# A change to a kernel

A Trainium2 kernel in Tile for eight cores. Each change is traced through the code before it is run; then its result is given, and at the end why.

## The inputs

From the reference program:

~~~python
kernel_name = 'mk_hybrid_d1_jaxref_r8_b0eea7'
~~~

The reference program's inputs, by name, type and shape, before any split over the cores:

~~~text
L0_attn_a_x: bfloat16 [4, 1024, 128]
L0_attn_a_Wv: bfloat16 [128, 256]
L0_attn_a_bv: bfloat16 [256]
L0_attn_a_Wg: bfloat16 [128, 256]
L0_attn_a_bg: bfloat16 [256]
L0_attn_a_Win: bfloat16 [128, 128]
L0_attn_a_bin_: bfloat16 [128]
L0_attn_a_Wout: bfloat16 [256, 128]
L0_attn_a_bout: bfloat16 [128]
L0_attn_a_g_qq: bfloat16 [128]
L0_attn_a_b_qq: bfloat16 [128]
L0_attn_a_g_qk: bfloat16 [128]
L0_attn_a_b_qk: bfloat16 [128]
L0_attn_a_g_lq: bfloat16 [128]
L0_attn_a_b_lq: bfloat16 [128]
L0_attn_a_g_lk: bfloat16 [128]
L0_attn_a_b_lk: bfloat16 [128]
L0_attn_b_q_w: bfloat16 [16, 64, 128]
L0_attn_b_q_b: bfloat16 [16, 1, 64]
L0_attn_b_k_w: bfloat16 [16, 64, 128]
L0_attn_b_k_b: bfloat16 [16, 1, 64]
L0_attn_b_v_w: bfloat16 [16, 64, 128]
L0_attn_b_v_b: bfloat16 [16, 1, 64]
L0_attn_b_l_w: bfloat16 [128, 1024]
L0_attn_b_l_b: bfloat16 [1, 128]
L0_ffn_Wr: bfloat16 [128, 8]
L0_ffn_W1: bfloat16 [8, 128, 512]
L0_ffn_b1: bfloat16 [8, 512]
L0_ffn_W2: bfloat16 [8, 512, 128]
L0_ffn_b2: bfloat16 [8, 128]
~~~

## The kernel

This version passes the check below.

~~~python
import numpy as np
import ml_dtypes
from concourse import mybir
import concourse.bass as bass
from concourse.libnrt import (
    PhysicalAddress,
    get_dma_mask_from_physical,
    logical_to_physical_core_id,
)
AF = mybir.ActivationFunctionType
ALU = mybir.AluOpType
AX = mybir.AxisListType
BF = mybir.dt.bfloat16
F32 = mybir.dt.float32
U32 = mybir.dt.uint32
POOL = mybir.EngineType.Pool
GROUPS = [list(range(8))]
C_ID, C_US, C_MD, C_ML, C_ONE, C_I8 = 0, 128, 256, 384, 512, 640
C_W = 648
CAP = 160.0
def input_shard_spec():
    return {
        "L0_attn_a_x": (("core_a", "core_b"), "hbm", None),
        "L0_attn_b_q_w": ("hbm", None, None),
        "L0_attn_b_q_b": ("hbm", None, None),
        "L0_attn_b_k_w": ("hbm", None, None),
        "L0_attn_b_k_b": ("hbm", None, None),
        "L0_attn_b_v_w": ("hbm", None, None),
        "L0_attn_b_v_b": ("hbm", None, None),
        "L0_attn_b_l_w": (None, "hbm"),
    }
def _const_table():
    t = np.zeros((128, C_W), np.float32)
    k = np.arange(128)[:, None]
    m = np.arange(128)[None, :]
    t[:, C_ID:C_ID + 128] = k == m
    t[:, C_US:C_US + 128] = k < m
    kt, mt = 4 * (k % 32) + k // 32, 4 * (m % 32) + m // 32
    t[:, C_MD:C_MD + 128] = ((kt // 32 == mt // 32) & (kt <= mt)) / 16.0
    t[:, C_ML:C_ML + 128] = kt // 32 < mt // 32
    t[:, C_ONE:C_ONE + 128] = 1.0
    t[:, C_I8:C_I8 + 8] = np.arange(8)[None, :]
    return t.astype(ml_dtypes.bfloat16)
def _first_engines(mask, n):
    out = 0
    for b in range(16):
        if mask >> b & 1 and n > 0:
            out |= 1 << b
            n -= 1
    assert n == 0
    return out
def _send_pair(tc, cc, sem, moves, n_eng=16):
    for arm in tc.SwitchCoreId([POOL], n=128):
        src = arm.pa.phys
        dst = src ^ 1
        pa = PhysicalAddress.from_phys(dst)
        mask = _first_engines(get_dma_mask_from_physical(src, dst), n_eng)
        o, i = moves(src & 1)
        cc.remote_dma(o, i, remote_sem=sem, pid=pa.pnc, routing_id=arm.pa.rid, dma_engine_mask=mask)
def kernel(tc, ins, outs):
    nc = tc.nc
    I = {k.replace("L0_", ""): v for k, v in ins.items()}
    out = outs[0]
    with (
        tc.sbuf_pool(name="const", bufs=1) as cp,
        tc.sbuf_pool(name="work", bufs=1) as wp,
    ):
        _body(tc, nc, I, out, cp, wp)
PE, ACT, DVE, SP = (mybir.EngineType.PE, mybir.EngineType.Activation, mybir.EngineType.DVE, mybir.EngineType.SP)
def _body(tc, nc, I, out, cp, wp):
    def CT(shape, name, dt=BF):
        return cp.tile(shape, dt, name=name)
    W = {}
    with tc.manual_schedule():
        nc.scalar.preload_act_table_set("natural_log_exp_and_others")
        x = CT([128, 4, 128], "x")
        nc.sync.dma_start(out=x[:], in_=I["attn_a_x"].rearrange("o (p s) d -> p (o s) d", s=4))
        C = CT([128, C_W], "C")
        ctab = nc.inline_tensor(_const_table(), name="ctab")
        nc.sync.dma_start(out=C[:], in_=ctab[:, :])
        win = CT([128, 128], "win")
        nc.sync.dma_start(out=win[:], in_=I["attn_a_Win"][:, :])
        rowa = CT([3, 128], "rowa")
        nc.sync.dma_start(out=rowa[0:1, :], in_=I["attn_a_bin_"].rearrange("(o c) -> o c", o=1))
        wv = CT([128, 256], "wv")
        nc.sync.dma_start(out=wv[:], in_=I["attn_a_Wv"][:, :])
        wg = CT([128, 256], "wg")
        nc.sync.dma_start(out=wg[:], in_=I["attn_a_Wg"][:, :])
        bvb = CT([1, 256], "bvb")
        nc.sync.dma_start(out=bvb[:], in_=I["attn_a_bv"].rearrange("(o c) -> o c", o=1))
        nc.sync.dma_start(out=rowa[1:3, :], in_=I["attn_a_bg"].rearrange("(r c) -> r c", c=128))
        rowb = CT([8, 128], "rowb")
        for r, nm in enumerate(["g_lk", "b_lk", "g_qq", "b_qq", "g_qk", "b_qk", "g_lq", "b_lq"]):
            nc.gpsimd.dma_start(out=rowb[r:r + 1, :], in_=I["attn_a_" + nm].rearrange("(o c) -> o c", o=1))
        rowc = CT([8, 128], "rowc")
        nc.gpsimd.dma_start(out=rowc[0:4, :], in_=I["attn_b_q_b"].rearrange("(a h) o p -> a (o h p)", h=2))
        nc.gpsimd.dma_start(out=rowc[4:8, :], in_=I["attn_b_k_b"].rearrange("(a h) o p -> a (o h p)", h=2))
        boutb = CT([128, 128], "boutb")
        nc.sync.dma_start(out=boutb[:], in_=I["attn_a_bout"].rearrange("(o c) -> o c", o=1).to_broadcast([128, 128]))
        wout = CT([128, 2, 128], "wout")
        nc.sync.dma_start(out=wout[:], in_=I["attn_a_Wout"].rearrange("(c p) d -> p c d", p=128))
        wr = CT([128, 8], "wr")
        nc.sync.dma_start(out=wr[:], in_=I["ffn_Wr"][:, :])
        b1r = CT([8, 512], "b1r")
        nc.sync.dma_start(out=b1r[:], in_=I["ffn_b1"][:, :])
        aw = {}
        for nm in ("q", "k", "v"):
            aw[nm] = CT([128, 4, 128], f"{nm}w")
            nc.sync.dma_start(out=aw[nm][:], in_=I[f"attn_b_{nm}_w"].rearrange("(a h) p d -> (h p) a d", h=2))
        lw = CT([128, 4, 128], "lw")
        nc.sync.dma_start(out=lw[:], in_=I["attn_b_l_w"].rearrange("c (a k) -> c a k", k=128))
        w1 = CT([128, 8, 512], "w1")
        w2 = CT([128, 8, 4, 128], "w2")
        for q in range(4):
            nc.sync.dma_start(out=w1[:, 2 * q:2 * q + 2, :], in_=I["ffn_W1"][2 * q:2 * q + 2].rearrange("e c h -> c e h"))
            nc.sync.dma_start(out=w2[:, 2 * q:2 * q + 2], in_=I["ffn_W2"][2 * q:2 * q + 2].rearrange("e (p k) c -> p e k c", k=4))
        b2blk = CT([32, 4, 128], "b2blk")
        nc.gpsimd.memset(b2blk[:], 0.0)
        for s in range(4):
            nc.sync.dma_start(out=b2blk[8 * s:8 * s + 8, s, :], in_=I["ffn_b2"][:, :])
        vbb = CT([128, 512], "vbb")
        nc.sync.dma_start(out=vbb[:], in_=I["attn_b_v_b"].rearrange("h o p -> o (h p)").to_broadcast([128, 512]))
        lbb = CT([128, 128], "lbb")
        nc.sync.dma_start(out=lbb[:], in_=I["attn_b_l_b"][:, :].to_broadcast([128, 128]))
        kvrecv = CT([128, 256], "kvrecv")
        kvdump = CT([128, 256], "kvdump")
        cntr = [CT([128, 8], f"cntr{i}", F32) for i in range(2)]
        cntd = [CT([128, 8], f"cntd{i}", F32) for i in range(2)]
        xoth = CT([128, 512], "xoth")
        proth = CT([128, 512], "proth")
        gath = CT([128, 8, 512], "gath")
        warm = CT([128, 512], "warm")
        nc.vector.memset(warm[:], 0.0)
        eps = CT([128, 1], "eps", F32)
        nc.vector.memset(eps[:], 1e-5)
        nc.gpsimd.memset(kvrecv[:], 0.0)
        nc.gpsimd.memset(kvdump[:], 0.0)
        for i in range(2):
            nc.gpsimd.memset(cntr[i][:], 0.0)
            nc.gpsimd.memset(cntd[i][:], 0.0)
        nc.vector.memset(gath[:], 0.0)
    shared = [kvrecv[:], kvdump[:], cntr[0][:], cntr[1][:], cntd[0][:], cntd[1][:], xoth[:], proth[:], gath[:]]
    with tc.collective(replica_groups=GROUPS, shared_outs=shared, sems=6) as cc:
        with tc.manual_schedule(engines={PE, ACT, DVE}):
            _compute(tc, nc, out, cp, wp, cc, dict(locals()))
def _compute(tc, nc, out, cp, wp, cc, L):
    x, C, rowa, rowb, rowc, win, wv, wg, bvb, wout, boutb, wr, b1r, w1, w2, b2blk, aw, lw, vbb, lbb = (
        L[k] for k in "x C rowa rowb rowc win wv wg bvb wout boutb wr b1r w1 w2 b2blk aw lw vbb lbb".split())
    kvrecv, kvdump, cntr, cntd, xoth, proth, gath, warm, eps = (
        L[k] for k in "kvrecv kvdump cntr cntd xoth proth gath warm eps".split())
    ident = C[:, C_ID:C_ID + 128]
    ustrict = C[:, C_US:C_US + 128]
    ones = C[:, C_ONE:C_ONE + 128]
    mm = nc.tensor.matmul
    def T(shape, dt, name):
        return wp.tile(shape, dt, name=name)
    def flat(t):
        return t[:].rearrange("p a b -> p (a b)")
    def ln_stats(src, nm):
        st = T([128, 4, 6], F32, "st" + nm)
        mv = T([128, 4, 2], F32, "mv" + nm)
        for s in range(4):
            nc.vector.bn_stats(st[:, s, :], src[:, s, :])
        for s in range(4):
            nc.vector.bn_aggr(mv[:, s, :], st[:, s, :])
        return mv
    def ln_apply(src, mv, nm):
        rs = T([128, 4], F32, "rs" + nm)
        xn = T([128, 4, 128], BF, "xn" + nm)
        nc.scalar.activation(rs[:], mv[:, :, 1], AF.Ln, bias=eps[:])
        nc.scalar.activation(rs[:], rs[:], AF.Exp, scale=-0.5)
        for s in range(4):
            eng = nc.gpsimd if s == 3 else nc.vector
            eng.tensor_scalar(xn[:, s, :], src[:, s, :], mv[:, s, 0:1], rs[:, s:s + 1], op0=ALU.subtract, op1=ALU.mult)
        return xn
    pp_cm = tc.psum_pool(name="ps1", bufs=1)
    pp = pp_cm.__enter__()
    def bank(dt=F32, n=512, tag="b", bufs=6):
        return pp.tile([128, n], dt, name=tag, tag=tag, bufs=bufs)
    def small(dt=F32, n=512):
        return bank(dt, n, "tr", 2)
    def keep_warm(n, small):
        wps = small()
        for _ in range(n):
            mm(wps[:], warm[:, 0:128], warm[:], start=True, stop=True)
    keep_warm(9, small)
    mv1 = ln_stats(x, "1")
    xn1 = ln_apply(x, mv1, "1")
    nc.scalar.preload_act_table_set("silu_and_others")
    cps = small(BF, 64)
    nc.tensor.transpose(cps[:, 0:3], rowa[:], C[0:3, C_ID:C_ID + 3])
    trp = small(BF)
    for s in range(4):
        nc.tensor.transpose(trp[:, s * 128:(s + 1) * 128], xn1[:, s, :], ident)
    cola = cp.tile([128, 3], F32, name="cola")
    xT = T([128, 512], BF, "xT1")
    def tok(ap, t, n=1):
        return ap[:, 128 * t:128 * (t + n)]
    def by_tile(ap):
        return ap.rearrange("c (s t q) -> c t s q", s=4, t=4)
    def by_row(ap):
        return ap.rearrange("c (t s q) -> c t s q", s=4, t=4)
    nc.vector.tensor_copy(by_row(xT[:]), by_tile(trp[:]))
    nc.vector.tensor_copy(cola[:], cps[:, 0:3])
    xsp = bank()
    mm(xsp[:], win[:], xT[:], start=True, stop=True)
    xs = T([128, 512], BF, "xs")
    nc.scalar.activation(xs[:], xsp[:], AF.Silu, bias=cola[:, 0:1])
    v = T([128, 4, 256], BF, "v")
    for h in range(2):
        vp = bank()
        for i in range(2):
            t = 2 * h + i
            mm(vp[:, i * 256:(i + 1) * 256], tok(xT[:], t), wv[:], start=True, stop=False)
            mm(vp[:, i * 256:(i + 1) * 256], ones[0:1, :], bvb[0:1, :], start=False, stop=True)
        nc.scalar.activation(v[:, 2 * h:2 * h + 2, :].rearrange("p a b -> p (a b)"), vp[:], AF.Silu)
    cpb = small(BF, 64)
    nc.tensor.transpose(cpb[:, 0:8], rowb[:], C[0:8, C_ID:C_ID + 8])
    colb = cp.tile([128, 8], F32, name="colb")
    nc.vector.tensor_copy(colb[:], cpb[:, 0:8])
    qk = {}
    for j, nm in enumerate(("lk", "qq", "qk", "lq")):
        qk[nm] = T([128, 512], BF, nm)
        nc.vector.tensor_scalar(qk[nm][:], xs[:], colb[:, 2 * j:2 * j + 1], colb[:, 2 * j + 1:2 * j + 2],
                                op0=ALU.mult, op1=ALU.add)
        if nm == "lk":
            lkp = small(BF)
            for t in range(4):
                nc.tensor.transpose(lkp[:, t * 128:(t + 1) * 128], tok(qk["lk"][:], t), ident)
            lkt = T([128, 512], BF, "lkt")
        if nm == "qq":
            nc.vector.tensor_copy(lkt[:], lkp[:])
    gT = T([128, 2, 512], BF, "gT")
    for e in range(2):
        gp = bank()
        mm(gp[:], wg[:, e * 128:(e + 1) * 128], xT[:], start=True, stop=True)
        nc.scalar.activation(gT[:, e, :], gp[:], AF.Silu, bias=cola[:, 1 + e:2 + e])
    nc.scalar.preload_act_table_set("natural_log_exp_and_others")
    kvp = bank()
    for t in range(4):
        mm(kvp[:, 0:256], lkt[:, t * 128:(t + 1) * 128], v[:, t, :], start=t == 0, stop=t == 3)
    kvs = T([128, 256], BF, "kvs")
    nc.vector.tensor_copy(kvs[:], kvp[:, 0:256])
    _send_pair(tc, cc, cc.sems[0], lambda odd: ((kvdump if odd else kvrecv)[:], kvs[:]))
    cc.wait_inc(cc.sems[0], 16, acquire=[kvrecv[:], kvdump[:]])
    qp = bank()
    lp = bank()
    for t in range(4):
        sl = slice(t * 128, (t + 1) * 128)
        mm(qp[:, sl], tok(qk["qk"][:], t), tok(qk["qq"][:], t), start=True, stop=True)
    for t in range(4):
        sl = slice(t * 128, (t + 1) * 128)
        mm(lp[:, sl], tok(qk["lk"][:], t), tok(qk["lq"][:], t), start=True, stop=True)
    kvt = T([128, 3, 256], BF, "kvt")
    kva = bank()
    for t in range(2):
        mm(kva[:, t * 256:(t + 1) * 256], lkt[:, t * 128:(t + 1) * 128], v[:, t, :], start=True, stop=True)
    kvb = bank()
    mm(kvb[:, 0:256], lkt[:, 256:384], v[:, 2, :], start=True, stop=True)
    md = C[:, C_MD:C_MD + 128].unsqueeze(1).to_broadcast([128, 4, 128])
    ml = C[:, C_ML:C_ML + 128].unsqueeze(1).to_broadcast([128, 4, 128])
    rm = T([128, 4, 128], BF, "rm")
    nc.vector.scalar_tensor_tensor(rm[:], qp[:].rearrange("p (a b) -> p a b", a=4), 0.0, md, op0=ALU.max, op1=ALU.mult)
    lm = T([128, 4, 128], BF, "lm")
    nc.vector.tensor_tensor(lm[:], lp[:].rearrange("p (a b) -> p a b", a=4), ml, op=ALU.mult)
    nc.scalar.activation(kvt[:, 0:2, :].rearrange("p a b -> p (a b)"), kva[:], AF.Copy)
    nc.scalar.activation(kvt[:, 2, :], kvb[:, 0:256], AF.Copy)
    nc.vector.tensor_tensor(rm[:], rm[:], rm[:], op=ALU.mult)
    nc.vector.tensor_tensor(lm[:], rm[:], lm[:], op=ALU.add)
    og = T([128, 2, 512], BF, "og")
    ops = [bank(), bank()]
    for e in range(2):
        es = slice(e * 128, (e + 1) * 128)
        for t in range(4):
            mm(tok(ops[e][:], t), v[:, t, es], lm[:, t, :], start=t == 0, stop=False, skip_group_check=True)
    for e in range(2):
        es = slice(e * 128, (e + 1) * 128)
        for t in range(3):
            mm(tok(ops[e][:], t + 1, 3 - t), kvt[:, t, es], tok(qk["lq"][:], t + 1, 3 - t),
               start=False, stop=False, skip_group_check=True)
        mm(ops[e][:], kvrecv[:, es], qk["lq"][:], start=False, stop=True, skip_group_check=True)
        nc.vector.tensor_tensor(by_tile(og[:, e, :]), by_row(ops[e][:]), by_row(gT[:, e, :]), op=ALU.mult)
    xpb = T([128, 4, 128], F32, "xpb")
    nc.gpsimd.tensor_tensor(xpb[:], x[:], boutb[:].unsqueeze(1).to_broadcast([128, 4, 128]), op=ALU.add)
    x1 = T([128, 4, 128], F32, "x1")
    yps = [bank(), bank()]
    for s in range(4):
        yp = yps[s // 2]
        for e in range(2):
            mm(yp[:, (s % 2) * 128:(s % 2 + 1) * 128], og[:, e, s * 128:(s + 1) * 128], wout[:, e, :], start=e == 0, stop=e == 1)
    for h in range(2):
        nc.vector.tensor_tensor(x1[:, 2 * h:2 * h + 2, :], yps[h][:, 0:256].rearrange("p (a b) -> p a b", a=2),
                                xpb[:, 2 * h:2 * h + 2, :], op=ALU.add)
    wT = {}
    KT = [cp.tile([128, 2, 1024], BF, name=f"KT{i}") for i in range(2)]
    for i in range(2):
        for g in range(2):
            nc.gpsimd.memset(KT[i][64 - 64 * g:128 - 64 * g, g, :], 0.0)
    b1c = cp.tile([128, 4, 8], F32, name="b1c")
    colc = cp.tile([128, 8], F32, name="colc")
    def prep_weights():
        cpc = small(BF, 64)
        nc.tensor.transpose(cpc[:, 0:8], rowc[:], C[0:8, C_ID:C_ID + 8])
        for k in range(4):
            nc.tensor.transpose(cpc[:, 8 + 8 * k:16 + 8 * k], b1r[:, k::4], C[0:8, C_ID:C_ID + 8])
        nc.scalar.activation(colc[:], cpc[:, 0:8], AF.Copy)
        nc.scalar.activation(b1c[:].rearrange("p a b -> p (a b)"), cpc[:, 8:40], AF.Copy)
        for nm in ("q", "k", "v", "l"):
            src = lw if nm == "l" else aw[nm]
            tp = bank(BF)
            for a in range(4):
                nc.tensor.transpose(tp[:, a * 128:(a + 1) * 128], src[:, a, :], ident)
            wT[nm] = T([128, 512], BF, "wT" + nm)
            nc.scalar.activation(wT[nm][:], tp[:], AF.Copy)
    def ffn(xr, nm, sem, cr, cd, outdt, bank, small, prep=None):
        mv = ln_stats(xr, "f" + nm)
        xn = ln_apply(xr, mv, "f" + nm)
        if prep:
            prep()
        else:
            keep_warm(16, small)
        trp = small(BF)
        for s in range(4):
            nc.tensor.transpose(trp[:, s * 128:(s + 1) * 128], xn[:, s, :], ident)
        xT = T([128, 512], BF, "xTf" + nm)
        nc.vector.tensor_copy(xT[:], trp[:])
        lg = small(F32, 32)
        for s in range(4):
            mm(lg[:, s * 8:(s + 1) * 8], xT[:, s * 128:(s + 1) * 128], wr[:], start=True, stop=True)
        hTs = {}
        def l1(e, dve=(3,)):
            hT = wp.tile([128, 4, 512], BF, name="hT", tag="hT", bufs=3)
            hTs[e] = hT
            for k in range(4):
                hp = bank()
                mm(hp[:], w1[:, e, k::4], xT[:], start=True, stop=True)
                if k in dve:
                    nc.vector.tensor_scalar(hT[:, k, :], hp[:], b1c[:, k, e:e + 1], 0.0, op0=ALU.add, op1=ALU.max)
                else:
                    nc.scalar.activation(hT[:, k, :], hp[:], AF.Relu, bias=b1c[:, k, e:e + 1])
        lg3 = lg[:].rearrange("p (s e) -> p s e", s=4)
        t8 = T([128, 4, 8], F32, "t8" + nm)
        ix = T([128, 4, 8], U32, "ix" + nm)
        for s in range(4):
            nc.vector.max(t8[:, s, :], lg3[:, s, :])
        for s in range(4):
            nc.vector.max_index(ix[:, s, :], t8[:, s, :], lg3[:, s, :])
        dd = T([128, 4, 8], F32, "dd" + nm)
        nc.vector.tensor_tensor(dd[:], lg3, t8[:, :, 0:1].to_broadcast([128, 4, 8]), op=ALU.subtract)
        ex = T([128, 4, 8], F32, "ex" + nm)
        ixf = T([128, 4, 2], F32, "ixf" + nm)
        nc.vector.tensor_copy(ixf[:], ix[:, :, 0:2])
        i8 = C[:, C_I8:C_I8 + 8].unsqueeze(1).to_broadcast([128, 4, 8])
        o1 = T([128, 4, 8], BF, "o1" + nm)
        M = T([128, 4, 8], BF, "M" + nm)
        nc.vector.tensor_tensor(o1[:], i8, ixf[:, :, 0:1].to_broadcast([128, 4, 8]), op=ALU.is_equal)
        nc.vector.tensor_tensor(M[:], i8, ixf[:, :, 1:2].to_broadcast([128, 4, 8]), op=ALU.is_equal)
        nc.vector.tensor_tensor(M[:], M[:], o1[:], op=ALU.add)
        ms = T([128, 8], BF, "ms" + nm)
        with nc.allow_low_precision(reason="small integers, exact in bf16"):
            nc.vector.tensor_reduce(ms[:], M[:].rearrange("p s e -> p e s"), op=ALU.add, axis=AX.X)
        l1(0, ())
        nc.scalar.activation(ex[:], dd[:], AF.Exp)
        cnt = small(F32, 64)
        mm(cnt[:, 0:8], ones, ms[:], start=True, stop=True)
        cs = T([128, 8], F32, "cs" + nm)
        nc.vector.tensor_copy(cs[:], cnt[:, 0:8])
        _send_pair(tc, cc, sem, lambda odd: ((cd if odd else cr)[:], cs[:]))
        cc.wait_inc(sem, 16, acquire=[cr[:], cd[:]])
        pos = small(F32, 64)
        for s in range(4):
            mm(pos[:, 8 * s:8 * s + 8], ustrict, ms[:], start=True, stop=s == 0)
            for k in range(s):
                mm(pos[:, 8 * s:8 * s + 8], ident, M[:, k, :], start=False, stop=k == s - 1)
        sm = T([128, 4], F32, "sm" + nm)
        nc.vector.tensor_reduce(sm[:], ex[:], op=ALU.add, axis=AX.X)
        rc = T([128, 4], F32, "rc" + nm)
        nc.vector.reciprocal(rc[:], sm[:])
        Wt = T([128, 4, 8], F32, "W" + nm)
        nc.vector.tensor_tensor(Wt[:], ex[:], M[:], op=ALU.mult)
        nc.vector.tensor_tensor(Wt[:], Wt[:], rc[:].unsqueeze(2).to_broadcast([128, 4, 8]), op=ALU.mult)
        l1(1, (0,))
        pb = T([128, 4, 8], F32, "pb" + nm)
        nc.vector.tensor_tensor(pb[:], pos[:, 0:32].rearrange("p (s e) -> p s e", s=4),
                                cr[:].unsqueeze(1).to_broadcast([128, 4, 8]), op=ALU.add)
        Wk = T([128, 4, 8], F32, "Wk" + nm)
        nc.vector.scalar_tensor_tensor(Wk[:], pb[:], CAP, Wt[:], op0=ALU.is_lt, op1=ALU.mult)
        Wb = T([128, 4, 8], BF, "Wb" + nm)
        nc.vector.tensor_copy(Wb[:], Wk[:])
        acc = T([128, 4, 128], F32, "acc" + nm)
        res = T([128, 4, 128], outdt, "res" + nm)
        def l2(e):
            y = bank()
            hT = hTs.pop(e)
            for s in range(4):
                for k in range(4):
                    mm(y[:, s * 128:(s + 1) * 128], hT[:, k, s * 128:(s + 1) * 128], w2[:, e, k, :],
                       start=k == 0, stop=k == 3)
            y3 = y[:].rearrange("p (s c) -> p s c", s=4)
            if e < 7:
                z = wp.tile([128, 4, 128], F32, name="z", tag="z", bufs=3)
                nc.vector.tensor_tensor(z[:], y3, Wk[:, :, e:e + 1].to_broadcast([128, 4, 128]), op=ALU.mult)
                nc.gpsimd.tensor_tensor(acc[:], acc[:], z[:], op=ALU.add)
            else:
                for s in range(4):
                    nc.vector.scalar_tensor_tensor(res[:, s, :], y3[:, s, :], Wk[:, s, e:e + 1], acc[:, s, :],
                                                   op0=ALU.mult, op1=ALU.add)
        wtp = small(BF, 128)
        nc.tensor.transpose(wtp[0:32, :], Wb[:].rearrange("p s e -> p (s e)"), ident)
        wt = T([32, 128], BF, "wt" + nm)
        nc.vector.tensor_copy(wt[:], wtp[0:32, :])
        bp = small()
        mm(bp[:], wt[:], b2blk[:].rearrange("p s c -> p (s c)"), start=True, stop=True)
        nc.vector.tensor_tensor(flat(acc), bp[:], flat(xr), op=ALU.add)
        for e in range(8):
            l2(e)
            if e < 6:
                l1(e + 2)
        return res
    x2 = ffn(x1, "1", cc.sems[1], cntr[0], cntd[0], F32, bank, small, prep_weights)
    keep_warm(16, small)
    mv3 = ln_stats(x2, "3")
    xn3 = ln_apply(x2, mv3, "3")
    tr3 = small(BF)
    for s in range(4):
        nc.tensor.transpose(tr3[:, s * 128:(s + 1) * 128], xn3[:, s, :], ident)
    xown = T([128, 512], BF, "xown")
    nc.vector.tensor_copy(xown[:], tr3[:])
    _send_pair(tc, cc, cc.sems[2], lambda odd: (xoth[:], xown[:]))
    cc.wait_inc(cc.sems[2], 16, acquire=[xoth[:]])
    x2b = T([128, 4, 128], F32, "x2b")
    nc.gpsimd.tensor_tensor(x2b[:], x2[:], lbb[:].unsqueeze(1).to_broadcast([128, 4, 128]), op=ALU.add)
    pp_cm.__exit__(None, None, None)
    halves = (xown, xoth)
    x3 = T([128, 4, 128], F32, "x3")
    with tc.psum_pool(name="ps2", bufs=1) as p2:
        def misc(n=512):
            return p2.tile([128, n], F32, name="misc", tag="misc", bufs=2)
        P = {"q": {}}
        def proj(nm, a, h, eng="dve"):
            ps = misc()
            mm(ps[:], wT[nm][:, a * 128:(a + 1) * 128], halves[h][:], start=True, stop=True)
            hs = slice(h * 512, (h + 1) * 512)
            c = a if nm == "q" else 4 + a
            if nm == "k":
                for g in range(2):
                    gs = slice(64 * g, 64 * g + 64)
                    nc.vector.tensor_scalar(KT[a % 2][gs, g, hs], ps[gs, :], colc[gs, c:c + 1], None, op0=ALU.add)
                return
            if h == 0:
                P[nm][a] = wp.tile([128, 1024], BF, name=f"{nm}T", tag=f"{nm}T", bufs=2)
            dst = P[nm][a][:, hs]
            if eng == "dve":
                nc.vector.tensor_scalar(dst, ps[:], colc[:, c:c + 1], None, op0=ALU.add)
            else:
                nc.scalar.activation(dst, ps[:], AF.Identity, bias=colc[:, c:c + 1])
        vt = T([128, 8, 512], BF, "vt")
        def vproj(t):
            ps = misc()
            mm(ps[:], halves[t // 4][:, (t % 4) * 128:(t % 4 + 1) * 128], wT["v"][:], start=True, stop=True)
            nc.vector.tensor_tensor(vt[:, t, :], ps[:], vbb[:], op=ALU.add)
        ctxT = T([128, 4, 1024], BF, "ctxT")
        S, E, Z, V, X = {}, {}, {}, {}, {}
        def scores(a, kt, h):
            s = p2.tile([128, 1024], F32, name="sc", tag="sc", bufs=2)
            for c in range(2):
                mm(s[:, c * 512:(c + 1) * 512], KT[a % 2][:, h, kt * 128:(kt + 1) * 128],
                   P["q"][a][:, c * 512:(c + 1) * 512], start=True, stop=True)
            if h == 0:
                Z[a, kt] = wp.tile([128, 2], F32, name="zz", tag="zz", bufs=4)
            e_ = wp.tile([128, 1024], BF, name="E", tag="E", bufs=8)
            nc.scalar.activation(e_[:], s[:], AF.Exp, scale=0.125, accum_out=Z[a, kt][:, h:h + 1])
            E[a, kt, h] = e_
        def vscale(a, kt):
            rz = wp.tile([128, 2], F32, name="rz", tag="rz", bufs=4)
            nc.vector.reciprocal(rz[:], Z[a, kt][:])
            vp = wp.tile([128, 2, 64], BF, name="vp", tag="vp", bufs=4)
            nc.vector.tensor_tensor(vp[:], vt[:, kt, a * 128:(a + 1) * 128].rearrange("p (h d) -> p h d", h=2),
                                    rz[:].unsqueeze(2).to_broadcast([128, 2, 64]), op=ALU.mult)
            V[a, kt] = vp
        def ctx(a, kt):
            if kt == 0:
                X[a] = [p2.tile([128, 512], F32, name=f"ctx{c}", tag=f"ctx{c}", bufs=1) for c in range(2)]
            for c in (1, 0):
                for h in range(2):
                    mm(X[a][c][64 * h:64 * h + 64, :], V[a, kt][:, h, :], E[a, kt, h][:, c * 512:(c + 1) * 512],
                       start=kt == 0, stop=kt == 7)
        def ctx_out(a):
            for c in (1, 0):
                if a == 3:
                    nc.scalar.activation(ctxT[:, a, c * 512:c * 512 + 256], X[a][c][:, 0:256], AF.Copy)
                    nc.vector.tensor_copy(ctxT[:, a, c * 512 + 256:c * 512 + 512], X[a][c][:, 256:512])
                else:
                    nc.vector.tensor_copy(ctxT[:, a, c * 512:(c + 1) * 512], X[a][c][:])
        LIN = {}
        def lin(a, c):
            if a == 0:
                LIN[c] = misc()
            for s in range(4):
                mm(LIN[c][:, s * 128:(s + 1) * 128], ctxT[:, a, c * 512 + s * 128:c * 512 + (s + 1) * 128],
                   wT["l"][:, a * 128:(a + 1) * 128], start=a == 0 and s == 0, stop=a == 3, skip_group_check=True)
        seq = [(a, kt) for a in range(4) for kt in range(8)]
        LAG = 2
        extra = {}
        def at(a, kt, f):
            extra.setdefault((a, kt), []).append(f)
        for t in range(8):
            at(0, max(t - 1, 0), lambda t=t: vproj(t))
        for a in range(3):
            at(a, 3, lambda a=a: proj("q", a + 1, 0))
            at(a, 4, lambda a=a: proj("q", a + 1, 1))
            at(a, 5, lambda a=a: proj("k", a + 1, 0))
            at(a, 6, lambda a=a: proj("k", a + 1, 1))
        for i, (a, c) in enumerate([(a, c) for a in range(3) for c in range(2)]):
            at(3, 2 + i if i < 6 else 7, lambda a=a, c=c: lin(a, c))
        proj("q", 0, 0, "act")
        proj("k", 0, 0)
        proj("q", 0, 1, "act")
        proj("k", 0, 1)
        for i, (a, kt) in enumerate(seq):
            scores(a, kt, 0)
            if i >= LAG:
                ctx(*seq[i - LAG])
                if seq[i - LAG][1] == 7:
                    ctx_out(seq[i - LAG][0])
            scores(a, kt, 1)
            if i >= 1:
                vscale(*seq[i - 1])
            for f in extra.get((a, kt), ()):
                f()
        vscale(*seq[-1])
        ctx(*seq[-2])
        ctx(*seq[-1])
        ctx_out(3)
        lin(3, 1)
        prs = T([128, 512], BF, "prs")
        nc.scalar.activation(prs[:, 0:256], LIN[1][:, 0:256], AF.Copy)
        nc.vector.tensor_copy(prs[:, 256:512], LIN[1][:, 256:512])
        _send_pair(tc, cc, cc.sems[3], lambda odd: (proth[:], prs[:]))
        cc.wait_inc(cc.sems[3], 16, acquire=[proth[:]])
        lin(3, 0)
        x3a = T([128, 512], F32, "x3a")
        nc.vector.tensor_tensor(x3a[:], LIN[0][:], flat(x2b), op=ALU.add)
        for h in range(2):
            hs = slice(h * 256, h * 256 + 256)
            nc.vector.tensor_tensor(flat(x3)[:, hs], x3a[:, hs], proth[:, hs], op=ALU.add)
    with tc.psum_pool(name="ps3", bufs=1) as p3:
        def bank3(dt=F32, n=512, tag="b", bufs=6):
            return p3.tile([128, n], dt, name=tag + "3", tag=tag, bufs=bufs)
        def small3(dt=F32, n=512):
            return bank3(dt, n, "tr", 2)
        x4 = ffn(x3, "2", cc.sems[4], cntr[1], cntd[1], BF, bank3, small3)
    x4f = x4[:].rearrange("p s c -> p (s c)")
    gs = cc.sems[5]
    for arm in tc.SwitchCoreId([POOL], n=512):
        r = arm.logical % 8
        if r == 0:
            cc.wait_inc(gs, 7 * 8, acquire=[gath[:]])
        else:
            src = arm.pa.phys
            dst = logical_to_physical_core_id(arm.logical - r, arm.node_id_4, trn_type="TRN2")
            pa = PhysicalAddress.from_phys(dst)
            mask = _first_engines(get_dma_mask_from_physical(src, dst), 8)
            cc.remote_dma(gath[:, r, :], x4f, remote_sem=gs, pid=pa.pnc, routing_id=arm.pa.rid, dma_engine_mask=mask)
    of = out.rearrange("b (g p s) d -> p (b g) (s d)", p=128, s=4)
    nc.scalar.dma_start(out=of[:, 0, :], in_=x4f)
    nc.sync.dma_start(out=of[:, 1:8, :], in_=gath[:, 1:8, :])
~~~

## The check

Each version is built for the chip and then run in the instruction-level simulator with its race detector on. The run must end, and the outputs must be finite and agree with the reference within bounds. A version can fail by a data race, a semaphore race, a deadlock, NaN or inf, wrong values, a read of memory that it has not written, or a refusal by the build. The simulator fills memory that was never written with NaN and refuses most reads of bytes that still belong to an earlier tile. Tile gives a tile its slot at its first write; tiles of one tag take their slots in the order in which the code first writes them, while other ready work may be reordered; a deadlock over slots is found when the kernel is built. The race detector takes semaphore waits and drains, with what follows from them, as order. Queue order serves between TensorE's matmuls and transposes, except in the row-tile case below; on another engine it does not order a compute instruction's write after an earlier compute instruction's read, whatever the distance. It also counts as data races, when nothing orders them, two engines on one PSUM bank and 32-partition quadrant, reads included; two matmuls from different row tiles of one tiling mode into one bank and quadrant; and two Pool instructions in which different Q7 cores both read or both write the same 16 partitions, the cores being counted from each operand's start partition. A wait on an engine's compute instruction covers its earlier compute instructions. Most reads of SBUF or PSUM bytes last written under another tensor's name are refused, padding included.

## Change 1, to the kernel above

~~~diff
--- before.py
+++ after.py
@@ -128,7 +128,7 @@
         cntd = [CT([128, 8], f"cntd{i}", F32) for i in range(2)]
         xoth = CT([128, 512], "xoth")
         proth = CT([128, 512], "proth")
-        gath = CT([128, 8, 512], "gath")
+        gaths = [CT([128, 8, 256], f"gath{h}") for h in range(2)]
         warm = CT([128, 512], "warm")
         nc.vector.memset(warm[:], 0.0)
         eps = CT([128, 1], "eps", F32)
@@ -138,16 +138,17 @@
         for i in range(2):
             nc.gpsimd.memset(cntr[i][:], 0.0)
             nc.gpsimd.memset(cntd[i][:], 0.0)
-        nc.vector.memset(gath[:], 0.0)
-    shared = [kvrecv[:], kvdump[:], cntr[0][:], cntr[1][:], cntd[0][:], cntd[1][:], xoth[:], proth[:], gath[:]]
-    with tc.collective(replica_groups=GROUPS, shared_outs=shared, sems=6) as cc:
+        for h in range(2):
+            nc.gpsimd.memset(gaths[h][:], 0.0)
+    shared = [kvrecv[:], kvdump[:], cntr[0][:], cntr[1][:], cntd[0][:], cntd[1][:], xoth[:], proth[:], gaths[0][:], gaths[1][:]]
+    with tc.collective(replica_groups=GROUPS, shared_outs=shared, sems=7) as cc:
         with tc.manual_schedule(engines={PE, ACT, DVE}):
             _compute(tc, nc, out, cp, wp, cc, dict(locals()))
 def _compute(tc, nc, out, cp, wp, cc, L):
     x, C, rowa, rowb, rowc, win, wv, wg, bvb, wout, boutb, wr, b1r, w1, w2, b2blk, aw, lw, vbb, lbb = (
         L[k] for k in "x C rowa rowb rowc win wv wg bvb wout boutb wr b1r w1 w2 b2blk aw lw vbb lbb".split())
-    kvrecv, kvdump, cntr, cntd, xoth, proth, gath, warm, eps = (
-        L[k] for k in "kvrecv kvdump cntr cntd xoth proth gath warm eps".split())
+    kvrecv, kvdump, cntr, cntd, xoth, proth, gaths, warm, eps = (
+        L[k] for k in "kvrecv kvdump cntr cntd xoth proth gaths warm eps".split())
     ident = C[:, C_ID:C_ID + 128]
     ustrict = C[:, C_US:C_US + 128]
     ones = C[:, C_ONE:C_ONE + 128]
@@ -164,15 +165,24 @@
         for s in range(4):
             nc.vector.bn_aggr(mv[:, s, :], st[:, s, :])
         return mv
-    def ln_apply(src, mv, nm):
+    def ln_apply(src, mv, nm, act=True):
         rs = T([128, 4], F32, "rs" + nm)
         xn = T([128, 4, 128], BF, "xn" + nm)
         nc.scalar.activation(rs[:], mv[:, :, 1], AF.Ln, bias=eps[:])
         nc.scalar.activation(rs[:], rs[:], AF.Exp, scale=-0.5)
-        for s in range(4):
-            eng = nc.gpsimd if s == 3 else nc.vector
-            eng.tensor_scalar(xn[:, s, :], src[:, s, :], mv[:, s, 0:1], rs[:, s:s + 1], op0=ALU.subtract, op1=ALU.mult)
+        if act:
+            nmr = T([128, 2], F32, "nmr" + nm)
+            nc.vector.scalar_tensor_tensor(nmr[:], mv[:, 2:4, 0], -1.0, rs[:, 2:4], op0=ALU.mult, op1=ALU.mult)
+        for s in range(2 if act else 4):
+            nc.vector.tensor_scalar(xn[:, s, :], src[:, s, :], mv[:, s, 0:1], rs[:, s:s + 1],
+                                    op0=ALU.subtract, op1=ALU.mult)
+        if act:
+            for s in (2, 3):
+                nc.scalar.activation(xn[:, s, :], src[:, s, :], AF.Identity, scale=rs[:, s:s + 1], bias=nmr[:, s - 2:s - 1])
         return xn
+    def transpose4(ps, xn):
+        for s in (0, 2, 1, 3):
+            nc.tensor.transpose(ps[:, s * 128:(s + 1) * 128], xn[:, s, :], ident)
     pp_cm = tc.psum_pool(name="ps1", bufs=1)
     pp = pp_cm.__enter__()
     def bank(dt=F32, n=512, tag="b", bufs=6):
@@ -183,15 +193,20 @@
         wps = small()
         for _ in range(n):
             mm(wps[:], warm[:, 0:128], warm[:], start=True, stop=True)
-    keep_warm(9, small)
+    keep_warm(8, small)
     mv1 = ln_stats(x, "1")
-    xn1 = ln_apply(x, mv1, "1")
+    xn1 = ln_apply(x, mv1, "1", act=False)
     nc.scalar.preload_act_table_set("silu_and_others")
+    vps = [bank(), bank()]
+    for h in range(2):
+        mm(vps[h][:].rearrange("p (a b) -> p a b", a=2), ones[0:1, :], bvb[0:1, :].unsqueeze(1).to_broadcast([1, 2, 256]),
+           start=True, stop=False, skip_group_check=True)
     cps = small(BF, 64)
     nc.tensor.transpose(cps[:, 0:3], rowa[:], C[0:3, C_ID:C_ID + 3])
     trp = small(BF)
     for s in range(4):
         nc.tensor.transpose(trp[:, s * 128:(s + 1) * 128], xn1[:, s, :], ident)
+    keep_warm(2, bank)
     cola = cp.tile([128, 3], F32, name="cola")
     xT = T([128, 512], BF, "xT1")
     def tok(ap, t, n=1):
@@ -200,42 +215,47 @@
         return ap.rearrange("c (s t q) -> c t s q", s=4, t=4)
     def by_row(ap):
         return ap.rearrange("c (t s q) -> c t s q", s=4, t=4)
+    nc.vector.tensor_copy(cola[:], cps[:, 0:3])
     nc.vector.tensor_copy(by_row(xT[:]), by_tile(trp[:]))
-    nc.vector.tensor_copy(cola[:], cps[:, 0:3])
     xsp = bank()
     mm(xsp[:], win[:], xT[:], start=True, stop=True)
+    cpb = small(BF, 64)
+    nc.tensor.transpose(cpb[:, 0:8], rowb[:], C[0:8, C_ID:C_ID + 8])
+    colb = cp.tile([128, 8], F32, name="colb")
+    nc.vector.tensor_copy(colb[:], cpb[:, 0:8])
     xs = T([128, 512], BF, "xs")
     nc.scalar.activation(xs[:], xsp[:], AF.Silu, bias=cola[:, 0:1])
     v = T([128, 4, 256], BF, "v")
     for h in range(2):
-        vp = bank()
         for i in range(2):
-            t = 2 * h + i
-            mm(vp[:, i * 256:(i + 1) * 256], tok(xT[:], t), wv[:], start=True, stop=False)
-            mm(vp[:, i * 256:(i + 1) * 256], ones[0:1, :], bvb[0:1, :], start=False, stop=True)
-        nc.scalar.activation(v[:, 2 * h:2 * h + 2, :].rearrange("p a b -> p (a b)"), vp[:], AF.Silu)
-    cpb = small(BF, 64)
-    nc.tensor.transpose(cpb[:, 0:8], rowb[:], C[0:8, C_ID:C_ID + 8])
-    colb = cp.tile([128, 8], F32, name="colb")
-    nc.vector.tensor_copy(colb[:], cpb[:, 0:8])
+            mm(vps[h][:, i * 256:(i + 1) * 256], tok(xT[:], 2 * h + i), wv[:], start=False, stop=i == 1,
+               skip_group_check=True)
+        nc.scalar.activation(v[:, 2 * h:2 * h + 2, :].rearrange("p a b -> p (a b)"), vps[h][:], AF.Silu)
+    keep_warm(2, small)
     qk = {}
-    for j, nm in enumerate(("lk", "qq", "qk", "lq")):
+    for nm in ("lk", "qq", "qk", "lq"):
+        j = ("lk", "qq", "qk", "lq").index(nm)
         qk[nm] = T([128, 512], BF, nm)
-        nc.vector.tensor_scalar(qk[nm][:], xs[:], colb[:, 2 * j:2 * j + 1], colb[:, 2 * j + 1:2 * j + 2],
-                                op0=ALU.mult, op1=ALU.add)
+        eng = nc.gpsimd if nm == "lq" else nc.vector
+        eng.tensor_scalar(qk[nm][:], xs[:], colb[:, 2 * j:2 * j + 1], colb[:, 2 * j + 1:2 * j + 2],
+                          op0=ALU.mult, op1=ALU.add)
         if nm == "lk":
             lkp = small(BF)
             for t in range(4):
                 nc.tensor.transpose(lkp[:, t * 128:(t + 1) * 128], tok(qk["lk"][:], t), ident)
             lkt = T([128, 512], BF, "lkt")
-        if nm == "qq":
+        if nm == "qk":
             nc.vector.tensor_copy(lkt[:], lkp[:])
     gT = T([128, 2, 512], BF, "gT")
     for e in range(2):
         gp = bank()
         mm(gp[:], wg[:, e * 128:(e + 1) * 128], xT[:], start=True, stop=True)
         nc.scalar.activation(gT[:, e, :], gp[:], AF.Silu, bias=cola[:, 1 + e:2 + e])
-    nc.scalar.preload_act_table_set("natural_log_exp_and_others")
+    qp = bank()
+    lp = bank()
+    for t in range(4):
+        sl = slice(t * 128, (t + 1) * 128)
+        mm(qp[:, sl], tok(qk["qk"][:], t), tok(qk["qq"][:], t), start=True, stop=True)
     kvp = bank()
     for t in range(4):
         mm(kvp[:, 0:256], lkt[:, t * 128:(t + 1) * 128], v[:, t, :], start=t == 0, stop=t == 3)
@@ -243,11 +263,6 @@
     nc.vector.tensor_copy(kvs[:], kvp[:, 0:256])
     _send_pair(tc, cc, cc.sems[0], lambda odd: ((kvdump if odd else kvrecv)[:], kvs[:]))
     cc.wait_inc(cc.sems[0], 16, acquire=[kvrecv[:], kvdump[:]])
-    qp = bank()
-    lp = bank()
-    for t in range(4):
-        sl = slice(t * 128, (t + 1) * 128)
-        mm(qp[:, sl], tok(qk["qk"][:], t), tok(qk["qq"][:], t), start=True, stop=True)
     for t in range(4):
         sl = slice(t * 128, (t + 1) * 128)
         mm(lp[:, sl], tok(qk["lk"][:], t), tok(qk["lq"][:], t), start=True, stop=True)
@@ -262,11 +277,14 @@
     rm = T([128, 4, 128], BF, "rm")
     nc.vector.scalar_tensor_tensor(rm[:], qp[:].rearrange("p (a b) -> p a b", a=4), 0.0, md, op0=ALU.max, op1=ALU.mult)
     lm = T([128, 4, 128], BF, "lm")
-    nc.vector.tensor_tensor(lm[:], lp[:].rearrange("p (a b) -> p a b", a=4), ml, op=ALU.mult)
+    nc.scalar.activation(flat(lm), lp[:], AF.Copy)
+    nc.vector.tensor_tensor(rm[:], rm[:], rm[:], op=ALU.mult)
+    nc.vector.tensor_tensor(lm[:], lm[:], ml, op=ALU.mult)
     nc.scalar.activation(kvt[:, 0:2, :].rearrange("p a b -> p (a b)"), kva[:], AF.Copy)
     nc.scalar.activation(kvt[:, 2, :], kvb[:, 0:256], AF.Copy)
-    nc.vector.tensor_tensor(rm[:], rm[:], rm[:], op=ALU.mult)
     nc.vector.tensor_tensor(lm[:], rm[:], lm[:], op=ALU.add)
+    nc.scalar.preload_act_table_set("natural_log_exp_and_others")
+    keep_warm(3, small)
     og = T([128, 2, 512], BF, "og")
     ops = [bank(), bank()]
     for e in range(2):
@@ -284,6 +302,7 @@
     nc.gpsimd.tensor_tensor(xpb[:], x[:], boutb[:].unsqueeze(1).to_broadcast([128, 4, 128]), op=ALU.add)
     x1 = T([128, 4, 128], F32, "x1")
     yps = [bank(), bank()]
+    keep_warm(2, small)
     for s in range(4):
         yp = yps[s // 2]
         for e in range(2):
@@ -317,11 +336,9 @@
         xn = ln_apply(xr, mv, "f" + nm)
         if prep:
             prep()
-        else:
-            keep_warm(16, small)
+        keep_warm(6 if prep else 12, small)
         trp = small(BF)
-        for s in range(4):
-            nc.tensor.transpose(trp[:, s * 128:(s + 1) * 128], xn[:, s, :], ident)
+        transpose4(trp, xn)
         xT = T([128, 512], BF, "xTf" + nm)
         nc.vector.tensor_copy(xT[:], trp[:])
         lg = small(F32, 32)
@@ -400,30 +417,33 @@
             if e < 7:
                 z = wp.tile([128, 4, 128], F32, name="z", tag="z", bufs=3)
                 nc.vector.tensor_tensor(z[:], y3, Wk[:, :, e:e + 1].to_broadcast([128, 4, 128]), op=ALU.mult)
-                nc.gpsimd.tensor_tensor(acc[:], acc[:], z[:], op=ALU.add)
+                if e == 0:
+                    bias2()
+                eng = nc.gpsimd if e < 6 else nc.vector
+                eng.tensor_tensor(acc[:], acc[:], z[:], op=ALU.add)
             else:
                 for s in range(4):
                     nc.vector.scalar_tensor_tensor(res[:, s, :], y3[:, s, :], Wk[:, s, e:e + 1], acc[:, s, :],
                                                    op0=ALU.mult, op1=ALU.add)
-        wtp = small(BF, 128)
-        nc.tensor.transpose(wtp[0:32, :], Wb[:].rearrange("p s e -> p (s e)"), ident)
-        wt = T([32, 128], BF, "wt" + nm)
-        nc.vector.tensor_copy(wt[:], wtp[0:32, :])
-        bp = small()
-        mm(bp[:], wt[:], b2blk[:].rearrange("p s c -> p (s c)"), start=True, stop=True)
-        nc.vector.tensor_tensor(flat(acc), bp[:], flat(xr), op=ALU.add)
+        def bias2():
+            wtp = small(BF, 128)
+            nc.tensor.transpose(wtp[0:32, :], Wb[:].rearrange("p s e -> p (s e)"), ident)
+            wt = T([32, 128], BF, "wt" + nm)
+            nc.vector.tensor_copy(wt[:], wtp[0:32, :])
+            bp = small()
+            mm(bp[:], wt[:], b2blk[:].rearrange("p s c -> p (s c)"), start=True, stop=True)
+            nc.vector.tensor_tensor(flat(acc), bp[:], flat(xr), op=ALU.add)
         for e in range(8):
             l2(e)
             if e < 6:
-                l1(e + 2)
+                l1(e + 2, (3,) if e < 4 else ())
         return res
     x2 = ffn(x1, "1", cc.sems[1], cntr[0], cntd[0], F32, bank, small, prep_weights)
-    keep_warm(16, small)
+    keep_warm(10, small)
     mv3 = ln_stats(x2, "3")
     xn3 = ln_apply(x2, mv3, "3")
     tr3 = small(BF)
-    for s in range(4):
-        nc.tensor.transpose(tr3[:, s * 128:(s + 1) * 128], xn3[:, s, :], ident)
+    transpose4(tr3, xn3)
     xown = T([128, 512], BF, "xown")
     nc.vector.tensor_copy(xown[:], tr3[:])
     _send_pair(tc, cc, cc.sems[2], lambda odd: (xoth[:], xown[:]))
@@ -487,9 +507,8 @@
                        start=kt == 0, stop=kt == 7)
         def ctx_out(a):
             for c in (1, 0):
-                if a == 3:
-                    nc.scalar.activation(ctxT[:, a, c * 512:c * 512 + 256], X[a][c][:, 0:256], AF.Copy)
-                    nc.vector.tensor_copy(ctxT[:, a, c * 512 + 256:c * 512 + 512], X[a][c][:, 256:512])
+                if a == 3 and c == 1:
+                    nc.scalar.activation(ctxT[:, a, c * 512:(c + 1) * 512], X[a][c][:], AF.Copy)
                 else:
                     nc.vector.tensor_copy(ctxT[:, a, c * 512:(c + 1) * 512], X[a][c][:])
         LIN = {}
@@ -516,7 +535,6 @@
         proj("q", 0, 0, "act")
         proj("k", 0, 0)
         proj("q", 0, 1, "act")
-        proj("k", 0, 1)
         for i, (a, kt) in enumerate(seq):
             scores(a, kt, 0)
             if i >= LAG:
@@ -524,6 +542,8 @@
                 if seq[i - LAG][1] == 7:
                     ctx_out(seq[i - LAG][0])
             scores(a, kt, 1)
+            if i == 0:
+                proj("k", 0, 1)
             if i >= 1:
                 vscale(*seq[i - 1])
             for f in extra.get((a, kt), ()):
@@ -534,8 +554,7 @@
         ctx_out(3)
         lin(3, 1)
         prs = T([128, 512], BF, "prs")
-        nc.scalar.activation(prs[:, 0:256], LIN[1][:, 0:256], AF.Copy)
-        nc.vector.tensor_copy(prs[:, 256:512], LIN[1][:, 256:512])
+        nc.scalar.activation(prs[:], LIN[1][:], AF.Copy)
         _send_pair(tc, cc, cc.sems[3], lambda odd: (proth[:], prs[:]))
         cc.wait_inc(cc.sems[3], 16, acquire=[proth[:]])
         lin(3, 0)
@@ -550,18 +569,20 @@
         def small3(dt=F32, n=512):
             return bank3(dt, n, "tr", 2)
         x4 = ffn(x3, "2", cc.sems[4], cntr[1], cntd[1], BF, bank3, small3)
-    x4f = x4[:].rearrange("p s c -> p (s c)")
-    gs = cc.sems[5]
-    for arm in tc.SwitchCoreId([POOL], n=512):
-        r = arm.logical % 8
-        if r == 0:
-            cc.wait_inc(gs, 7 * 8, acquire=[gath[:]])
-        else:
-            src = arm.pa.phys
-            dst = logical_to_physical_core_id(arm.logical - r, arm.node_id_4, trn_type="TRN2")
-            pa = PhysicalAddress.from_phys(dst)
-            mask = _first_engines(get_dma_mask_from_physical(src, dst), 8)
-            cc.remote_dma(gath[:, r, :], x4f, remote_sem=gs, pid=pa.pnc, routing_id=arm.pa.rid, dma_engine_mask=mask)
     of = out.rearrange("b (g p s) d -> p (b g) (s d)", p=128, s=4)
-    nc.scalar.dma_start(out=of[:, 0, :], in_=x4f)
-    nc.sync.dma_start(out=of[:, 1:8, :], in_=gath[:, 1:8, :])
+    for h in range(2):
+        hs = slice(h * 256, h * 256 + 256)
+        gs = cc.sems[5 + h]
+        for arm in tc.SwitchCoreId([POOL], n=512):
+            r = arm.logical % 8
+            if r == 0:
+                cc.wait_inc(gs, 7 * 8, acquire=[gaths[h][:]])
+            else:
+                src = arm.pa.phys
+                dst = logical_to_physical_core_id(arm.logical - r, arm.node_id_4, trn_type="TRN2")
+                pa = PhysicalAddress.from_phys(dst)
+                mask = _first_engines(get_dma_mask_from_physical(src, dst), 8)
+                cc.remote_dma(gaths[h][:, r, :], flat(x4)[:, hs], remote_sem=gs, pid=pa.pnc, routing_id=arm.pa.rid,
+                              dma_engine_mask=mask)
+        nc.scalar.dma_start(out=of[:, 0, hs], in_=flat(x4)[:, hs])
+        nc.sync.dma_start(out=of[:, 1:8, hs], in_=gaths[h][:, 1:8, :])
~~~

### Trace

1. Hunks in order.
   - `gath` becomes two `gaths` of [128, 8, 256], zeroed on Pool instead of Vector. `sems=7`, and the `L` names change.
   - `ln_apply` gains `act=True`, with a `nmr` tile and two ScalarE slices. `transpose4` is new.
   - The first `keep_warm` has a different count. Bias matmuls open two `vps` banks early, and a `keep_warm(2, bank)` takes a "b" slot.
   - `cola` is copied before `xT`, and the `cpb`/`colb` block moves up. The v matmuls accumulate onto the bias.
   - `lq` moves to Pool, `lkt` is copied after `qk`, and the `qp` matmuls move before `kvp`.
   - `lm` goes through a ScalarE copy, and the table preload moves later.
   - The `ffn` warm counts change, `bias2` moves into `l2(0)`, and the e=6 accumulate is on Vector.
   - `proj("k", 0, 1)` moves inside the loop; `ctx_out(3)` and `prs` change engines.
   - The final gather is split into halves on sems 5 and 6.

2. `gaths` names and bytes. `dict(locals())` in `_body` holds `gaths`, and the second lookup string and its target tuple both name it; no `gath` use remains. Size per partition: 8·512·2 = 8192 bytes before, 2·8·256·2 = 8192 after. The zeroing stays before `tc.collective`, where both tiles stand in `shared`, as does `kvrecv`, which Pool also zeroes. All rows are therefore written, row 0 included.

3. `ln_apply`. `nmr[:]` is [128, 2]; `mv[:, 2:4, 0]` is [128, 2] with step 2, `rs[:, 2:4]` is [128, 2]. The value is -mean·rstd, and `Identity` gives rs·x - mean·rs, which equals (x - mean)·rs. Slice s uses `nmr[:, s - 2:s - 1]`: column 0 for s=2, column 1 for s=3. Vector writes s=0,1, ScalarE s=2,3, so all four slices are written. The Trainium skill's "ScalarE: Activation LUTs" allows per-partition pointer operands for scale and bias, and says the cheap functions are in every set. The tile names nmrf1, nmr3 and nmrf2 are distinct. With `act=False` the loop runs over four slices on Vector. `transpose4` covers 0, 2, 1, 3, and nothing accumulates in that bank.

4. `vps` accumulation. The bias matmul has K=1, moving [1, 2, 256] with a zero step, and output [128, 2, 256], which is 512 fp32, exactly one bank. `start=True` clears the bank and sets the bits of all 512 columns. Then for h=0, i=0 columns 0-255 take `start=False`, which adds; i=1 adds to 256-511. h=1 does the same in its own bank. Does any matmul clear these bits in between? The transposes, the warm matmuls and `xsp` use other slots, and both `vps` are live until their Silu. `stop` is never set over columns 0-255, but the skill's "PSUM" page says `last_mm` has no observable effect, and `skip_group_check=True` is on all three calls. K=1 uses only row tile 0 and K=128 is the full array, so they are not two row tiles of one tiling mode.

5. "b" slots, six, in order of first write. `vps[0]`→0, `vps[1]`→1, warm→2, `xsp`→3, gp0→4, gp1→5, then `qp`, `kvp`, `lp`, `kva`, `kvb`, `ops[0]`, `ops[1]` and the two `yps`, as slots come free. Could `qp` wait on something behind it? The warm tile's two matmuls precede `qp` on TensorE, so its slot comes free without anything behind `qp`. By `yps[1]`, ScalarE's `lm` copy, which needs only `lp`, has given back the slot of `lp`. No cycle there.

6. "tr" slots, two. warm→0, `cps`→1, `trp`→0, `cpb`→1 after the `cola` copy, which now precedes `xT` on Vector and needs only `cps`. warm→0 after the `xT` copy, `lkp`→1 after `colb`. The next two warms take 0 and then 1, the latter after `lkt`. `lkt` is copied after `qk`, with no "tr" tile opened between. `kvp` reads `lkt` after TensorE's `qp`, and `qp` needs only `qk` and `qq`, which Vector makes before `lkt`. This order runs through.

7. `lq` on Pool. `tensor_scalar` takes SBUF `xs` and [128, 1] fp32 columns of `colb`, all from partition 0, so each Q7 core keeps its own 16 partitions and PSUM is not touched. If Pool put the first pair exchange ahead of `lq`, would that hang? The exchange needs `kvs`, made from `lkt` and `v` on each core, neither of which reads `lq`. It completes, then `lq` runs.

8. `lm`. ScalarE writes `flat(lm)` from `lp`; Vector multiplies by `ml` and then adds `rm`. `ml` is 0 or 1, so rounding to bf16 before or after the mask gives the same values. `rm` is squared before the add. ScalarE up to the late preload runs Silu and Copy; the next Ln comes after the preload. This part agrees with the old arithmetic.

9. `bias2`. `l2(0)` is called after `def bias2`, so the name exists. "tr" inside `ffn`, from `trp` on: `trp`, `lg`, `cnt`, `pos`, `wtp` after `cs`, `bp` after `pb`. On TensorE `y` of e=0 comes first, then the `Wb` transpose, then `bp`. On Vector `z` waits on `y`, `wt` on `wtp`, `acc` on `bp`. `acc` is therefore written before the first Pool add reads it. e=0..5 add on Pool, e=6 on Vector reads Pool's `acc`, e=7 reads Vector's; Tile places the waits. `z` keeps three slots, and the last reader of each is Pool or Vector. hT: e=0,1, then `l1(2)` after `l2(0)`, never above three. The warm tiles in the "2" run come from `small3`, the passed `small`.

10. `proj("k", 0, 1)`. `scores(0, 0, h)` reads `KT[0][:, h, 0:128]`, which `proj("k", 0, 0)` and the Pool zeroes wrote, and both halves of `P["q"][0]`, written by the two q calls. Columns 512-1023 are first read at kt=4, i=4; the write is at i=0. "misc" has two slots, each read directly by Vector or ScalarE. The two `LIN` tiles take them from (3,2) on, after the last `proj` at (2,6), as before.

11. `ctx_out(3)` and `prs`. c=1 goes wholly to ScalarE, c=0 wholly to Vector: 512 columns each, in separate banks `ctx1` and `ctx0`. `prs` is 512 columns from `LIN[1]` on ScalarE. Every column is still written, and the reader of each bank is a single engine.

12. Final gather. `flat(x4)[:, hs]` is [128, 256], as is `gaths[h][:, r, :]`; h=0 covers s=0,1 and h=1 covers s=2,3. Each sender's mask has 8 engines, so 7 senders give 56, and `7 * 8` is the wait, on `cc.sems[5]` for h=0 and `cc.sems[6]` for h=1. Could increments of h=1 meet the wait of h=0? Separate semaphores exclude it. `acquire=[gaths[h][:]]` orders the SP store after the wait on core 0; elsewhere the store reads the zeroes. The stores `of[:, 0, hs]` and `of[:, 1:8, hs]` are disjoint and together cover 512 columns of all 8 rows. Seven semaphores are indexed 0 to 6. The builder's limit on `sems` is not printed.

13. Weighing. No step ended in a fault. The riskiest new access is the accumulation onto the early bias in `vps`; it closes on `start=True` over the full 512 columns in banks held until Silu. The second is the split gather, closed by `gs = cc.sems[5 + h]`. What remains open is how the simulator treats a group without a stop on half of its bank, which `skip_group_check=True` answers. The forecast is a pass.

Verdict before the run: it passes the check (chance of passing: 86 in 100).

### Result

The version passed the check.

## Why change 1 passed

A near version read memory that it had not written, or went out of bounds:

~~~text
concourse.bass_interp.WorkerFailure: Worker process crashed during simulation: 5 (exit code 1)
Worker 5 raised RuntimeError: Attempt to read data for sbuf tensor acc1_779 (id: 93) accessed memory that's uninitialized
~~~

From that version to this one:

~~~diff
--- before.py
+++ after.py
@@ -418,4 +418,6 @@
                 z = wp.tile([128, 4, 128], F32, name="z", tag="z", bufs=3)
                 nc.vector.tensor_tensor(z[:], y3, Wk[:, :, e:e + 1].to_broadcast([128, 4, 128]), op=ALU.mult)
+                if e == 0:
+                    bias2()
                 eng = nc.gpsimd if e < 6 else nc.vector
                 eng.tensor_tensor(acc[:], acc[:], z[:], op=ALU.add)
@@ -434,6 +436,4 @@
         for e in range(8):
             l2(e)
-            if e == 0:
-                bias2()
             if e < 6:
                 l1(e + 2, (3,) if e < 4 else ())
~~~

The near version broke at the moved bias block. `acc` is a fresh tile whose only initial write is the last line of `bias2`: `nc.vector.tensor_tensor(flat(acc), bp[:], flat(xr), op=ALU.add)`. The change takes that line out of the straight path before the expert loop and puts it inside `l2(0)`. There it stands behind `if e == 0: bias2()`, after the `z` multiply and before `eng.tensor_tensor(acc[:], acc[:], z[:], op=ALU.add)`, so in program order the bias and residual are written before the first accumulate reads them. Tile draws its dependencies from the order in which accesses are traced, so the Pool add waits for Vector's write.

The near version calls `bias2()` after `l2(0)` returns. The e=0 add then reads `acc` with no writer before it, and the simulator stops with "sbuf tensor acc1_779 ... accessed memory that's uninitialized"; `acc1` is `"acc" + nm` with nm "1", the first `ffn`. Those two moved lines are the only difference. Had the read not been refused, `bias2` would then have overwritten `acc` and dropped expert 0's term (not run).

On a chip. No chip run of this version is shown, and a pass in the simulator leaves that open.

The trace in hindsight. The forecast was right. Step 9 decided it: "`acc` is therefore written before the first Pool add reads it". Step 13 ranked `vps` and the split gather as riskiest and passed over `acc`, the place the near version broke. Recounted, step 5's order of first writes up to `yps` holds, since it counts the one warm tile in "b" and the other warm tiles use "tr". The result settles the doubts on `sems=7` and on the group without a stop on half its bank.

To carry over. When the block that first writes an accumulator is moved into a helper called from the accumulating loop, check that the call stands before the first read-modify-write of that accumulator, not merely in the same iteration.
